# Two GroupNorm residual blocks: Gaussian-weighted channel shifts, then Hadamard channel mixing

A Trainium2 kernel in raw Bass, and a series of changes to it. Each change is traced through the code, then its result is given.

Sixteen images of 384 channels pass through `ring`, which holds 12 places, while the vector and scalar engines gather the first GroupNorm's statistics. Each of the 48 blocks of 8 channels has its own offset: up to 9 blocks whose offset stays inside the image are shifted by transposes and banded matmuls on the tensor engine, and a runtime loop under `If(active > FAST)` serves all the rest when there are more. The altered blocks are patched into `ring` and a second GroupNorm is computed. Then, for each image, the scalar engine normalises three channel tiles, the vector engine (image 0) and Pool (the others) form the sum and difference of the first and last, `high` and `low` split the operands into two fp16 parts, the tensor engine multiplies them by a 128 × 128 Hadamard matrix, and the vector engine adds the product into `ring` for the store. All order between engines comes from explicit semaphores, many of which count images.

## The inputs

The reference program's inputs, by name, type and shape:

~~~text
x: float32 [16, 384, 32, 32]
L0_conv_offset: float32 [48, 2]
~~~

## The kernel

This version passes the check below.

~~~python
import numpy as np
import concourse.bass as bass
from concourse import mybir
from contextlib import ExitStack
FP32 = mybir.dt.float32
FP16 = mybir.dt.float16
INT32 = mybir.dt.int32
ALU = mybir.AluOpType
ACT = mybir.ActivationFunctionType
AX = mybir.AxisListType
BATCH, CHANNELS, HEIGHT, WIDTH = 16, 384, 32, 32
PIXELS = HEIGHT * WIDTH
OFFSETS = 48
BIND = CHANNELS // OFFSETS
PX_SCALE = 64.0
CT = CHANNELS // 128
GROUP = CHANNELS // 32
EPS = 1e-5
TARGET = 512
ROUND = 12582912.0
FAR = 31.5
HALF_SCALE = 256.0
RING = 12
EXTRA = BATCH - RING
DEEP = 3
FAST = 9
TAPS_X, TAPS_Y = WIDTH, 6
MORE_LINKS = 33
CHUNKS = 8
LATE_PATCH = {4: (0, 1), 5: (2,), 6: (3,), 7: (4, 5)}
SUM_PAIRS = [(a, b) for a in range(CT) for b in range(CT) if abs(a - b) <= 1]
CLUSTER = 8
CLUSTERS = OFFSETS // CLUSTER
SP_CLUSTERS, ACT_CLUSTERS = (0, 1, 2), (5, 4, 3)
POOL_LOW = range(3, BATCH, 2)
G_IOTA, G_DX, G_DY, G_NEAR = 0, 48, 83, 92
G_ROW = G_NEAR + 44
G_COL = G_ROW + CHUNKS
G_EYE = G_COL + 1
G_SUM = G_EYE + 128
G_END = G_SUM + 128 * len(SUM_PAIRS)
def geometry_constants():
    g = np.zeros((128, G_END), np.float32)
    p = np.arange(128)
    yi, xi = p // WIDTH, p % WIDTH
    g[:, G_IOTA:G_IOTA + OFFSETS] = np.arange(OFFSETS)
    g[:, G_DX:G_DX + 32] = xi[:, None] - np.arange(32)[None]
    g[:, G_DX + 32:G_DX + 35] = [-1, 0, 1]
    g[:, G_DY:G_DY + 6] = yi[:, None] - np.arange(6)[None] + 1
    g[:, G_DY + 6:G_DY + 9] = [-1, 0, 1]
    g[:, G_NEAR:G_NEAR + 44] = np.abs(g[:, G_DX:G_DX + 44]) <= 1
    g[:, G_ROW:G_ROW + CHUNKS] = 4 * np.arange(CHUNKS)[None] + yi[:, None]
    g[:, G_COL] = xi
    g[:, G_EYE:G_EYE + 128] = np.eye(128)
    for n, (a, b) in enumerate(SUM_PAIRS):
        g[:, G_SUM + 128 * n:G_SUM + 128 * (n + 1)] = (128 * b + p[:, None]) // GROUP == (128 * a + p[None]) // GROUP
    return g
def hadamard_constants():
    h = np.array([[1.0]], np.float32)
    while h.shape[0] < 128:
        h = np.block([[h, h], [h, -h]])
    return np.concatenate([h, -h], axis=1).astype(np.float16)
def place_of(i):
    return (i - EXTRA) % RING
def blocks_in(u):
    return (FAST - u + DEEP - 1) // DEEP
def build(nc, x_pad, offset, geo, had, out):
    ds = bass.ds
    x1_rows = nc.dram_tensor("x1_rows", [CHANNELS, BATCH * PIXELS], FP32).ap()
    stat_rows = nc.dram_tensor("stat_rows", [CHANNELS, BATCH * 2], FP32).ap()
    gn_rows = nc.dram_tensor("gn_rows", [CHANNELS, BATCH * 2], FP32).ap()
    x_bcp = x_pad[:, PIXELS:PIXELS + CHANNELS * PIXELS].rearrange("b (t c n) -> b c t n", t=CT, c=128)
    out_v = out.rearrange("b (t c) h w -> b c t (h w)", t=CT)
    ctx = ExitStack()
    with ctx:
        def sb(name, shape, dt=FP32):
            return ctx.enter_context(nc.sbuf_tensor(name, shape, dt))
        def sem(name):
            return ctx.enter_context(nc.semaphore(name))
        ring = sb("ring", [128, CT, RING, PIXELS])
        blk = sb("blk", [128, 2 * DEEP, PIXELS])
        other_a = sb("other_a", [128, PIXELS])
        parts = sb("parts", [128, 2, 2, CT, PIXELS], FP16)
        geo_sb = sb("geo_sb", [128, G_END])
        had_sb = sb("had_sb", [128, 2, 128], FP16)
        off_sb = sb("off_sb", [128, 2 * OFFSETS])
        rank = sb("rank", [128, OFFSETS])
        scrap = sb("scrap", [128, 4])
        count_f = sb("count_f", [128, 1])
        count_i = sb("count_i", [128, 1], INT32)
        sel = sb("sel", [128, FAST, 5])
        norm = sb("norm", [128, FAST, 2])
        view = sb("view", [128, FAST, CHUNKS + 1])
        place = sb("place", [128, FAST, 3], INT32)
        rows = sb("rows", [128, OFFSETS + CLUSTERS], INT32)
        halfstat = sb("halfstat", [128, 4, CT - 1, 2, 6])
        pivot = sb("pivot", [128, BATCH])
        sums = sb("sums", [128, 2, BATCH])
        stat = sb("stat", [128, CT, BATCH, 2])
        gn = sb("gn", [128, CT, BATCH, 2])
        tmp = sb("tmp", [128, 3, CT, BATCH])
        moment = sb("moment", [128, CT, BATCH])
        blk_gn = sb("blk_gn", [128, FAST, 2])
        blk_half = sb("blk_half", [128, DEEP, 2, 6])
        blk_stat = sb("blk_stat", [128, DEEP, 2])
        early = parts[:, :, :, :, :].rearrange("p a b c d -> p (a b c d)").bitcast(FP32)
        wide = early[:, 0:OFFSETS * OFFSETS]
        flip = early[:, 0:2 * PIXELS].rearrange("p (u j c) -> p u j c", u=2, c=128)
        conv_w = early[:, OFFSETS * OFFSETS:OFFSETS * OFFSETS + FAST * TAPS_Y * TAPS_X]\
            .rearrange("p (k y x) -> p k y x", k=FAST, y=TAPS_Y)
        spare = OFFSETS * OFFSETS + FAST * TAPS_Y * TAPS_X
        px = early[:, spare:spare + 5 * OFFSETS].rearrange("p (v f) -> p v f", v=5)
        spare += 5 * OFFSETS
        wk = early[:, spare:spare + 6 * OFFSETS].rearrange("p (v f) -> p v f", v=6)
        spare += 6 * OFFSETS
        taps = early[:, spare:spare + FAST * 44].rearrange("p (k d) -> p k d", k=FAST)
        spare += FAST * 44
        place_f = early[:, spare:spare + FAST * 3].rearrange("p (k d) -> p k d", k=FAST)
        ps = [ctx.enter_context(nc.psum_tensor(f"ps{n}", [128, 2, 512], FP32)) for n in range(4)]
        load_done = [sem(f"load_done{n}") for n in range(4)]
        const_in = sem("const_in")
        dve_link = sem("dve_link")
        stat_done = sem("stat_done")
        sum_stat_done = sem("sum_stat_done")
        rank_done = sem("rank_done")
        place_done = sem("place_done")
        exp_in = sem("exp_in")
        exp_done = sem("exp_done")
        conv_w_done = sem("conv_w_done")
        sum_in = sem("sum_in")
        sum_done = sem("sum_done")
        std_in = sem("std_in")
        std_done = sem("std_done")
        gn_done = sem("gn_done")
        x_in = [sem(f"x_in{u}") for u in range(DEEP)]
        shift_in = [sem(f"shift_in{u}") for u in range(DEEP)]
        gn_in = [sem(f"gn_in{k}") for k in range(FAST)]
        centred = sem("centred")
        flipped = sem("flipped")
        flip_masked = sem("flip_masked")
        convolved = sem("convolved")
        x1_done = sem("x1_done")
        blk_stat_done = sem("blk_stat_done")
        blk_out = [sem(f"blk_out{u}") for u in range(DEEP)]
        xn_done = [sem(f"xn_done{t}") for t in range(CT)]
        mixed = [sem(f"mixed_{name}") for name in ("a", "b")]
        high_done = [sem(f"high_done_{name}") for name in ("a", "b", "w")]
        low_done = [sem(f"low_done_{name}") for name in ("a", "b", "w")]
        product_done = sem("product_done")
        result_done = sem("result_done")
        store_done = [sem(f"store_done{u}") for u in range(2)]
        reload_done = sem("reload_done")
        patch_done = sem("patch_done")
        late_patch_done = sem("late_patch_done")
        stat_patched = sem("stat_patched")
        gn_out = sem("gn_out")
        stat_out = sem("stat_out")
        more_link = sem("more_link")
        more_placed = sem("more_placed")
        more_exp_in = sem("more_exp_in")
        more_exp_done = sem("more_exp_done")
        more_conv_w = sem("more_conv_w")
        more_in = sem("more_in")
        more_centred = sem("more_centred")
        more_flipped = sem("more_flipped")
        more_masked = sem("more_masked")
        more_convolved = sem("more_convolved")
        more_ready = sem("more_ready")
        more_out = sem("more_out")
        more_patched = sem("more_patched")
        block = ctx.enter_context(nc.Block())
        def bc(ap, shape):
            return ap.broadcast_to(shape)
        def first_tile(n):
            return blk[:, n % 2, :]
        def last_tile(n):
            return blk[:, 2 + n % 2, :]
        middle = blk[:, 4, :]
        def sum_a(n):
            return blk[:, 5, :] if n % 2 == 0 else other_a[:, :]
        def mix_a(eng, n):
            eng.wait_ge(xn_done[0], n + 1)
            eng.wait_ge(xn_done[2], n + 1)
            if n >= 2:
                eng.wait_ge(low_done[0], n - 1)
            eng.tensor_tensor(sum_a(n), first_tile(n), last_tile(n), ALU.add).then_inc(mixed[0], 1)
        def mix_b(eng, n):
            eng.wait_ge(mixed[0], n + 1)
            eng.tensor_tensor(last_tile(n), first_tile(n), last_tile(n), ALU.subtract).then_inc(mixed[1], 1)
        def low(eng, n, s, source):
            eng.wait_ge(high_done[s], n + 1)
            if n >= 2:
                eng.wait_ge(product_done, CT * (n - 1))
            eng.tensor_tensor(parts[:, n % 2, 1, s, :], source, parts[:, n % 2, 0, s, :], ALU.subtract).then_inc(low_done[s], 1)
        def patch(eng, clusters, first, count, signal, ready=None):
            def row_of(n):
                return eng.value_load(rows[0:1, n:n + 1], min_val=0, max_val=CHANNELS - BIND)
            def fetch(f, row):
                tile, part = BIND * f // 128, BIND * f % 128
                eng.dma_start(ring[part:part + BIND, tile, 0:count, :],
                              x1_rows[ds(row, BIND), first * PIXELS:(first + count) * PIXELS]
                              .rearrange("c (b n) -> c b n", n=PIXELS)).then_inc(signal, 16)
            for cluster in clusters:
                members = range(CLUSTER * cluster, CLUSTER * (cluster + 1))
                if ready is None:
                    for f in members:
                        fetch(f, row_of(f))
                else:
                    with eng.If(row_of(OFFSETS + cluster) < FAST * BIND):
                        for f in members:
                            row = row_of(f)
                            with eng.If(row < FAST * BIND):
                                ready()
                                fetch(f, row)
        def fast_blocks_out(eng):
            for u in range(DEEP):
                eng.wait_ge(blk_out[u], 32 * blocks_in(u))
        def patch_kept(eng, clusters, active):
            with eng.If(active > FAST):
                eng.wait_ge(more_out, 32 * (OFFSETS - FAST))
                fast_blocks_out(eng)
                patch(eng, clusters, EXTRA, RING, more_patched)
                eng.wait_ge(more_patched, 16 * OFFSETS)
            patch(eng, clusters, EXTRA, RING, patch_done, lambda: fast_blocks_out(eng))
        @block.sync
        def _(sp):
            sp.dma_start(off_sb[:, :], bc(offset.rearrange("(a f) k -> a (f k)", a=1), [128, 2 * OFFSETS])).then_inc(const_in, 16)
            sp.dma_start(geo_sb[:, :], geo).then_inc(const_in, 16)
            sp.dma_start(had_sb[:, :, :], had.rearrange("p (s n) -> p s n", s=2)).then_inc(const_in, 16)
            for i in range(BATCH):
                if i >= 4:
                    sp.wait_ge(load_done[i % 4], 16 * (i // 4))
                if i >= RING:
                    sp.wait_ge(stat_done, i - RING + 1)
                    sp.wait_ge(sum_stat_done, i - RING + 1)
                sp.dma_start(ring[:, :, place_of(i), :], x_bcp[i]).then_inc(load_done[i % 4], 16)
            def fetch_shifted(k):
                at = sp.value_load(place[0:1, k, 2:3], min_val=1, max_val=PIXELS * (CHANNELS - BIND + 2) - 1)
                if k >= DEEP:
                    sp.wait_ge(flipped, k - DEEP + 1)
                sp.dma_start(blk[:, DEEP + k % DEEP, :],
                             x_pad[:, ds(at, BIND * PIXELS)].rearrange("b (c n) -> b c n", c=BIND)).then_inc(shift_in[k % DEEP], 16)
            def fetch_plain(k):
                at = sp.value_load(place[0:1, k, 1:2], min_val=PIXELS, max_val=PIXELS * (CHANNELS - BIND + 1))
                if k >= DEEP:
                    sp.wait_ge(blk_out[k % DEEP], 32 * (k // DEEP))
                sp.dma_start(blk[:, k % DEEP, :],
                             x_pad[:, ds(at, BIND * PIXELS)].rearrange("b (c n) -> b c n", c=BIND)).then_inc(x_in[k % DEEP], 16)
            def fetch_gn(k):
                at = sp.value_load(place[0:1, k, 0:1], min_val=0, max_val=CHANNELS - BIND)
                sp.dma_start(blk_gn[:, k, :], gn_rows[ds(at, BIND), :].rearrange("c (b k) -> b c k", k=2)).then_inc(gn_in[k], 16)
            sp.wait_ge(place_done, 1)
            for k in range(DEEP):
                fetch_shifted(k)
                fetch_plain(k)
            sp.wait_ge(gn_done, 1)
            sp.dma_start(gn_rows.rearrange("(t c) n -> c t n", t=CT), gn[:, :, :, :].rearrange("c t b k -> c t (b k)")).then_inc(gn_out, 16)
            sp.wait_ge(gn_out, 16)
            for k in range(DEEP):
                fetch_gn(k)
            for k in range(DEEP, FAST + 1):
                if k < FAST:
                    fetch_gn(k)
                    fetch_shifted(k)
                if k > DEEP:
                    fetch_plain(k - 1)
            active = sp.value_load(count_i[0:1, 0:1], min_val=0, max_val=OFFSETS)
            with sp.If(active > FAST):
                for u in range(DEEP):
                    sp.wait_ge(blk_out[u], 32 * blocks_in(u))
                with sp.Fori(FAST, OFFSETS) as k:
                    m = k - FAST
                    sp.wait_ge(more_placed, 1)
                    sp.sem_clear(more_placed)
                    c_at = sp.value_load(place[0:1, 0, 0:1], min_val=0, max_val=CHANNELS - BIND)
                    x_at = sp.value_load(place[0:1, 0, 1:2], min_val=PIXELS, max_val=PIXELS * (CHANNELS - BIND + 1))
                    s_at = sp.value_load(place[0:1, 0, 2:3], min_val=1, max_val=PIXELS * (CHANNELS - BIND + 2) - 1)
                    sp.dma_start(blk[:, 0, :], x_pad[:, ds(x_at, BIND * PIXELS)].rearrange("b (c n) -> b c n", c=BIND)).then_inc(more_in, 16)
                    sp.dma_start(blk[:, DEEP, :], x_pad[:, ds(s_at, BIND * PIXELS)].rearrange("b (c n) -> b c n", c=BIND)).then_inc(more_in, 16)
                    sp.dma_start(blk_gn[:, 0, :], gn_rows[ds(c_at, BIND), :].rearrange("c (b k) -> b c k", k=2)).then_inc(more_in, 16)
                    sp.wait_ge(more_ready, m + 1)
                    sp.dma_start(x1_rows[ds(k * BIND, BIND), :].rearrange("c (b n) -> b c n", b=BATCH), blk[:, 0, :]).then_inc(more_out, 16)
                    sp.dma_start(stat_rows[ds(c_at, BIND), :].rearrange("c (b k) -> b c k", k=2), blk_stat[:, 0, :]).then_inc(more_out, 16)
            def store(i):
                n = i - EXTRA
                sp.wait_ge(result_done, CT * (n + 1))
                if n >= 2:
                    sp.wait_ge(store_done[n % 2], 16 * (n // 2))
                sp.dma_start(out_v[i % BATCH], ring[:, :, place_of(i), :]).then_inc(store_done[n % 2], 16)
            def reload(j):
                sp.wait_ge(store_done[j % 2], 16 * (j // 2 + 1))
                sp.dma_start(ring[:, :, j, :], x_bcp[j]).then_inc(reload_done, 16)
            patch_kept(sp, SP_CLUSTERS, active)
            for n in range(BATCH):
                if n == EXTRA:
                    reload(n - 1)
                store(n + EXTRA)
                if 1 <= n < EXTRA:
                    reload(n - 1)
                if n in LATE_PATCH:
                    if n == min(LATE_PATCH):
                        with sp.If(active > FAST):
                            sp.wait_ge(reload_done, 16 * EXTRA)
                            patch(sp, range(CLUSTERS), 0, EXTRA, more_patched)
                            sp.wait_ge(more_patched, 16 * 2 * OFFSETS)
                    patch(sp, LATE_PATCH[n], 0, EXTRA, late_patch_done, lambda: sp.wait_ge(reload_done, 16 * EXTRA))
            for u in range(2):
                sp.wait_ge(store_done[u], 16 * (BATCH // 2))
        @block.gpsimd
        def _(pool):
            def leave(k, u):
                c_at = pool.value_load(place[0:1, k, 0:1], min_val=0, max_val=CHANNELS - BIND)
                pool.wait_ge(x1_done, k + 1)
                pool.dma_start(x1_rows[BIND * k:BIND * (k + 1), :].rearrange("c (b n) -> b c n", b=BATCH), blk[:, u, :]).then_inc(blk_out[u], 16)
                pool.wait_ge(blk_stat_done, k + 1)
                pool.dma_start(stat_rows[ds(c_at, BIND), :].rearrange("c (b k) -> b c k", k=2), blk_stat[:, u, :]).then_inc(blk_out[u], 16)
            pool.wait_ge(rank_done, 1)
            pool.wait_ge(place_done, 1)
            pool.wait_ge(stat_out, 16)
            for k in range(FAST):
                leave(k, k % DEEP)
            active = pool.value_load(count_i[0:1, 0:1], min_val=0, max_val=OFFSETS)
            fast_blocks_out(pool)
            with pool.If(active > FAST):
                pool.wait_ge(more_out, 32 * (OFFSETS - FAST))
            pool.dma_start(stat[:, :, :, :].rearrange("p t b k -> p t (b k)"),
                          stat_rows.rearrange("(t c) n -> c t n", t=CT)).then_inc(stat_patched, 16)
            for s in range(2):
                pool.wait_ge(high_done[s], 1)
            for n in range(1, BATCH):
                mix_a(pool, n)
                mix_b(pool, n)
                if n in POOL_LOW:
                    low(pool, n, 2, middle)
        @block.scalar
        def _(act):
            act.wait_ge(exp_in, 1)
            act.activation(taps[:, :, :], taps[:, :, :], ACT.Exp, scale=-2.0).then_inc(exp_done, 1)
            for i in range(BATCH):
                act.wait_ge(load_done[i % 4], 16 * (i // 4 + 1))
                image = ring[:, CT - 1, place_of(i), :]
                if i >= 2:
                    act.wait_ge(sum_stat_done, i - 1)
                unused = [ps[2 * (i % 2) + n][:, :, :].rearrange("p a n -> p (a n)") for n in range(2)]
                act.activation(pivot[:, i:i + 1], image[:, 0:1], ACT.Copy)
                act.activation(unused[0], image, ACT.Identity,
                               bias=image[:, 0:1], scale=-1.0, accum_out=sums[:, 0, i:i + 1])
                act.activation(unused[1], image, ACT.Square,
                               bias=image[:, 0:1], scale=-1.0, accum_out=sums[:, 1, i:i + 1]).then_inc(sum_stat_done, 1)
            act.wait_ge(std_in, 1)
            act.activation(tmp[:, 1, :, :], tmp[:, 1, :, :], ACT.Sqrt).then_inc(std_done, 1)
            def centre(k, u):
                act.wait_ge(shift_in[u], 16 * (k // DEEP + 1))
                act.wait_ge(gn_in[k], 16)
                act.activation(blk[:, DEEP + u, :], blk[:, DEEP + u, :], ACT.Identity,
                               bias=blk_gn[:, k, 0:1], scale=1.0).then_inc(centred, 1)
            act.wait_ge(gn_done, 1)
            act.dma_start(stat_rows.rearrange("(t c) n -> c t n", t=CT), stat[:, :, :, :].rearrange("c t b k -> c t (b k)")).then_inc(stat_out, 16)
            for k in range(FAST):
                centre(k, k % DEEP)
            active = act.value_load(count_i[0:1, 0:1], min_val=0, max_val=OFFSETS)
            with act.If(active > FAST):
                with act.Fori(FAST, OFFSETS) as k:
                    m = k - FAST
                    act.wait_ge(more_exp_in, m + 1)
                    act.activation(taps[:, 0:1, :], taps[:, 0:1, :], ACT.Exp, scale=-2.0).then_inc(more_exp_done, 1)
                    act.wait_ge(more_in, 48 * m + 48)
                    act.activation(blk[:, DEEP, :], blk[:, DEEP, :], ACT.Identity,
                                   bias=blk_gn[:, 0, 0:1], scale=1.0).then_inc(more_centred, 1)
            patch_kept(act, ACT_CLUSTERS, active)
            act.wait_ge(std_in, 2)
            act.activation(tmp[:, 1, :, :], tmp[:, 1, :, :], ACT.Sqrt).then_inc(std_done, 1)
            act.wait_ge(gn_done, 2)
            def normalise(n, t, target):
                i = n + EXTRA
                act.activation(target, ring[:, t, place_of(i), :], ACT.Identity,
                               bias=gn[:, t, i % BATCH, 1:2], scale=gn[:, t, i % BATCH, 0:1]).then_inc(xn_done[t], 1)
            def outer_tiles(n):
                if n == RING:
                    act.wait_ge(late_patch_done, 16 * FAST)
                if n >= 2:
                    act.wait_ge(mixed[1], n - 1)
                normalise(n, 0, first_tile(n))
                if n >= 2:
                    act.wait_ge(low_done[1], n - 1)
                normalise(n, 2, last_tile(n))
            def middle_tile(n):
                if n >= 1:
                    act.wait_ge(low_done[2], n)
                normalise(n, 1, middle)
                if n >= 2:
                    act.wait_ge(product_done, CT * (n - 1))
                act.wait_ge(xn_done[1], n + 1)
                high(n, 2, middle)
            def high_a(n):
                act.wait_ge(mixed[0], n + 1)
                high(n, 0, sum_a(n))
            def high_b(n):
                act.wait_ge(mixed[1], n + 1)
                high(n, 1, last_tile(n))
            def high(n, s, source):
                act.activation(parts[:, n % 2, 0, s, :], source, ACT.Copy).then_inc(high_done[s], 1)
            act.wait_ge(patch_done, 16 * FAST)
            outer_tiles(0)
            middle_tile(0)
            for n in range(BATCH):
                if n == 0:
                    high_a(n)
                if n + 1 < BATCH:
                    outer_tiles(n + 1)
                if n > 0:
                    high_a(n)
                high_b(n)
                if n + 1 < BATCH:
                    middle_tile(n + 1)
        @block.tensor
        def _(pe):
            pe.wait_ge(const_in, 48)
            def group_sums(turn):
                for step in range(2):
                    pe.wait_ge(sum_in, 2 * turn + step + 1)
                    for n, (a, b) in enumerate(SUM_PAIRS):
                        last = pe.matmul(ps[0][:, step, BATCH * a:BATCH * (a + 1)],
                                         geo_sb[:, G_SUM + 128 * n:G_SUM + 128 * (n + 1)],
                                         stat[:, b, :, 0] if step == 0 else moment[:, b, :],
                                         start=(n == 0), stop=(n == len(SUM_PAIRS) - 1))
                    last.then_inc(sum_done, 1)
            group_sums(0)
            pe.wait_ge(gn_done, 1)
            pe.wait_ge(conv_w_done, 1)
            eye = geo_sb[:, G_EYE:G_EYE + 128]
            def transpose_block(pixels, shifted):
                for j in range(CHUNKS):
                    last = pe.transpose(pixels[:, j // 4, 128 * (j % 4):128 * (j % 4 + 1)],
                                        shifted[:, 128 * j:128 * (j + 1)], eye)
                return last
            def convolve_block(sums, pixels, weights):
                for bank in range(2):
                    seen = 16 * bank
                    for j in range(3 * bank, 3 * bank + 5):
                        lo = max(4 * j - 1, 16 * bank)
                        hi = min(4 * j + 5, 16 * bank + 16)
                        for a, b in ((lo, seen), (seen, hi)):
                            if a < b:
                                last = pe.matmul(sums[:, bank, 32 * (a - 16 * bank):32 * (b - 16 * bank)],
                                                 pixels[:, j, :], weights[:, a - (4 * j - 1):b - (4 * j - 1), :],
                                                 start=(j == 3 * bank), stop=(j == 3 * bank + 4 and b == hi))
                        seen = hi
                return last
            def transposes(k):
                pe.wait_ge(centred, k + 1)
                if k >= 2:
                    pe.wait_ge(flip_masked, k - 1)
                transpose_block(ps[k % 2], blk[:, DEEP + k % DEEP, :]).then_inc(flipped, 1)
            def convolve(k):
                pe.wait_ge(flip_masked, k + 1)
                if k >= 2:
                    pe.wait_ge(x1_done, k - 1)
                convolve_block(ps[2 + k % 2], flip[:, k % 2], conv_w[:, k]).then_inc(convolved, 1)
            transposes(0)
            for k in range(FAST):
                if k + 1 < FAST:
                    transposes(k + 1)
                convolve(k)
            pe.wait_ge(rank_done, 1)
            active = pe.value_load(count_i[0:1, 0:1], min_val=0, max_val=OFFSETS)
            with pe.If(active > FAST):
                pe.wait_ge(x1_done, FAST)
                with pe.Fori(FAST, OFFSETS) as k:
                    m = k - FAST
                    pe.wait_ge(more_centred, m + 1)
                    transpose_block(ps[0], blk[:, DEEP, :]).then_inc(more_flipped, 1)
                    pe.wait_ge(more_masked, m + 1)
                    pe.wait_ge(more_conv_w, m + 1)
                    convolve_block(ps[2], flip[:, 1], conv_w[:, 0]).then_inc(more_convolved, 1)
            group_sums(1)
            operands = (((2, 0), (0, 0)), ((2, 1), (0, 0)), ((2, 0), (1, 0)))
            for n in range(BATCH):
                for m in range(CT):
                    if CT * n + m >= 4:
                        pe.wait_ge(result_done, CT * n + m - 3)
                    sums = ps[(CT * n + m) % 4]
                    for at, (s, sign) in enumerate(operands[m]):
                        pe.wait_ge(low_done[s], n + 1)
                        for h in range(2):
                            for part in range(2):
                                last = pe.matmul(sums[:, h, :], had_sb[:, sign, :],
                                                 parts[:, n % 2, part, s, 512 * h:512 * (h + 1)],
                                                 start=(at == 0 and part == 0), stop=(at == 1 and part == 1))
                    last.then_inc(product_done, 1)
        @block.vector
        def _(dve):
            links = [0]
            def link(ins):
                links[0] += 1
                ins.then_inc(dve_link, 1)
                dve.wait_ge(dve_link, links[0])
            dve.wait_ge(const_in, 48)
            iota = geo_sb[:, G_IOTA:G_IOTA + OFFSETS]
            off_v = off_sb[:, :].rearrange("p (f k) -> p k f", k=2)
            o, rnd = wk[:, 0:2, :], px[:, 1:3, :]
            link(dve.tensor_scalar(o, off_v, PX_SCALE, 64.0, ALU.mult, ALU.min))
            link(dve.tensor_scalar(o, o, -64.0, None, ALU.max))
            link(dve.tensor_scalar(wk[:, 2:4, :], o, ROUND, None, ALU.add))
            link(dve.tensor_scalar(rnd, wk[:, 2:4, :], ROUND, None, ALU.subtract))
            link(dve.tensor_tensor(px[:, 3:5, :], o, rnd, ALU.subtract))
            dve.tensor_copy(px[:, 0, :], iota)
            link(dve.tensor_tensor(wk[:, 4:6, :], rnd, rnd, ALU.mult))
            link(dve.tensor_scalar(wk[:, 4:6, :], wk[:, 4:6, :], FAR * FAR, None, ALU.is_lt))
            link(dve.tensor_tensor(wk[:, 0, :], wk[:, 4, :], wk[:, 5, :], ALU.mult))
            link(dve.tensor_reduce(count_f[:, :], wk[:, 0, :], AX.X, ALU.add))
            dve.tensor_copy(count_i[:, :], count_f[:, :])
            link(dve.scalar_tensor_tensor(wk[:, 1, :], wk[:, 0, :], -float(OFFSETS), iota, ALU.mult, ALU.add))
            wide_v = wide.rearrange("p (f g) -> p f g", f=OFFSETS)
            full = [128, OFFSETS, OFFSETS]
            link(dve.tensor_tensor(wide_v, bc(wk[:, 1:2, :], full),
                                   bc(wk[:, 1, :].rearrange("p (f o) -> p f o", o=1), full), ALU.is_lt))
            link(dve.tensor_reduce(rank[:, :], wide_v, AX.X, ALU.add))
            link(dve.tensor_scalar(wk[:, 0, :], rank[:, :], float(BIND), None, ALU.mult))
            link(dve.tensor_reduce(wk[:, 1, 0:CLUSTERS], wk[:, 0, :].rearrange("p (a b) -> p a b", b=CLUSTER), AX.X, ALU.min))
            dve.tensor_copy(rows[:, 0:OFFSETS], wk[:, 0, :])
            dve.tensor_copy(rows[:, OFFSETS:], wk[:, 1, 0:CLUSTERS]).then_inc(rank_done, 1)
            def slot_parameters(slot_ids, n, link, placed, exp_in, exp_done, exp_count, weighed):
                keep = slice(0, n)
                shape = [128, n, OFFSETS]
                hit = wide[:, 0:n * OFFSETS].rearrange("p (k f) -> p k f", k=n)
                pick = wide[:, n * OFFSETS:2 * n * OFFSETS].rearrange("p (k f) -> p k f", k=n)
                rank_v = rank[:, :].rearrange("p (o f) -> p o f", o=1)
                link(dve.tensor_tensor(hit, bc(rank_v, shape), bc(slot_ids, shape), ALU.is_equal))
                for v in range(5):
                    link(dve.tensor_tensor(pick, hit, bc(px[:, v:v + 1, :], shape), ALU.mult))
                    link(dve.tensor_reduce(sel[:, keep, v], pick, AX.X, ALU.add))
                f, dx, dy = sel[:, keep, 0:1], sel[:, keep, 1:2], sel[:, keep, 2:3]
                link(dve.tensor_scalar(place_f[:, keep, 0:1], f, float(BIND), None, ALU.mult))
                link(dve.tensor_scalar(place_f[:, keep, 1:2], f, float(BIND * PIXELS), float(PIXELS), ALU.mult, ALU.add))
                link(dve.scalar_tensor_tensor(place_f[:, keep, 2:3], dy, -float(WIDTH), dx, ALU.mult, ALU.subtract))
                link(dve.tensor_scalar(place_f[:, keep, 2:3], place_f[:, keep, 2:3], 1.0 - PIXELS, PIXELS - 1.0, ALU.max, ALU.min))
                link(dve.tensor_tensor(place_f[:, keep, 2:3], place_f[:, keep, 2:3], place_f[:, keep, 1:2], ALU.add))
                dve.tensor_copy(place[:, keep, :], place_f[:, keep, :]).then_inc(placed, 1)
                link(dve.tensor_tensor(taps[:, keep, 0:35], bc(geo_sb[:, G_DX:G_DX + 35].rearrange("p (o d) -> p o d", o=1), [128, n, 35]),
                                       bc(sel[:, keep, 3:4], [128, n, 35]), ALU.add))
                link(dve.tensor_tensor(taps[:, keep, 35:44], bc(geo_sb[:, G_DY:G_DY + 9].rearrange("p (o d) -> p o d", o=1), [128, n, 9]),
                                       bc(sel[:, keep, 4:5], [128, n, 9]), ALU.add))
                dve.tensor_tensor(taps[:, keep, :], taps[:, keep, :], taps[:, keep, :], ALU.mult).then_inc(exp_in, 1)
                link(dve.tensor_tensor(view[:, keep, 0:CHUNKS], bc(geo_sb[:, G_ROW:G_ROW + CHUNKS].rearrange("p (o d) -> p o d", o=1), [128, n, CHUNKS]),
                                       bc(dy, [128, n, CHUNKS]), ALU.subtract))
                link(dve.tensor_tensor(view[:, keep, CHUNKS:], bc(geo_sb[:, G_COL:G_COL + 1].rearrange("p (o d) -> p o d", o=1), [128, n, 1]),
                                       dx, ALU.subtract))
                link(dve.tensor_scalar(view[:, keep, :], view[:, keep, :], 15.5, None, ALU.subtract))
                link(dve.tensor_tensor(view[:, keep, :], view[:, keep, :], view[:, keep, :], ALU.mult))
                link(dve.tensor_scalar(view[:, keep, :], view[:, keep, :], 256.0, None, ALU.is_lt))
                link(dve.tensor_tensor(view[:, keep, 0:CHUNKS], view[:, keep, 0:CHUNKS], bc(view[:, keep, CHUNKS:], [128, n, CHUNKS]), ALU.mult))
                dve.wait_ge(exp_done, exp_count)
                link(dve.tensor_tensor(taps[:, keep, :], taps[:, keep, :],
                                       bc(geo_sb[:, G_NEAR:G_NEAR + 44].rearrange("p (o d) -> p o d", o=1), [128, n, 44]), ALU.mult))
                link(dve.tensor_reduce(norm[:, keep, 0:1], taps[:, keep, 32:35], AX.X, ALU.add))
                link(dve.tensor_reduce(norm[:, keep, 1:2], taps[:, keep, 41:44], AX.X, ALU.add))
                link(dve.reciprocal(norm[:, keep, :], norm[:, keep, :]))
                link(dve.tensor_tensor(taps[:, keep, 0:32], taps[:, keep, 0:32], bc(norm[:, keep, 0:1], [128, n, 32]), ALU.mult))
                link(dve.tensor_tensor(taps[:, keep, 35:41], taps[:, keep, 35:41], bc(norm[:, keep, 1:2], [128, n, 6]), ALU.mult))
                link(dve.tensor_tensor(conv_w[:, keep, :, :],
                                       bc(taps[:, keep, 35:41].rearrange("p k (y o) -> p k y o", o=1), [128, n, 6, 32]),
                                       bc(taps[:, keep, 0:32].rearrange("p k (o x) -> p k o x", o=1), [128, n, 6, 32]), ALU.mult))
                dve.tensor_copy(norm[:, keep, :], norm[:, keep, :]).then_inc(weighed, 1)
            def slot_ids(k, n):
                return geo_sb[:, ds(G_IOTA + k, n)].rearrange("p (k o) -> p k o", o=1)
            slot_parameters(slot_ids(0, FAST), FAST, link, place_done, exp_in, exp_done, 1, conv_w_done)
            def combine(i):
                dve.wait_ge(stat_done, i + 1)
                for t in range(CT - 1):
                    last = dve.bn_aggr(stat[:, t, i, :], halfstat[:, i % 4, t, :, :].rearrange("p h s -> p (h s)"))
                return last
            for i in range(BATCH):
                dve.wait_ge(load_done[i % 4], 16 * (i // 4 + 1))
                for t in range(CT - 1):
                    for h in range(2):
                        last = dve.bn_stats(halfstat[:, i % 4, t, h, :], ring[:, t, place_of(i), 512 * h:512 * (h + 1)])
                last.then_inc(stat_done, 1)
                if i >= 1:
                    combine(i - 1)
            link(combine(BATCH - 1))
            dve.wait_ge(sum_stat_done, BATCH)
            deviation, second_moment = tmp[:, 1, 0, :], tmp[:, 2, 0, :]
            link(dve.tensor_scalar(deviation, sums[:, 0, :], 1.0 / PIXELS, None, ALU.mult))
            dve.tensor_tensor(stat[:, CT - 1, :, 0], pivot[:, :], deviation, ALU.subtract)
            link(dve.tensor_tensor(second_moment, deviation, deviation, ALU.mult))
            link(dve.scalar_tensor_tensor(stat[:, CT - 1, :, 1], sums[:, 1, :], 1.0 / PIXELS, second_moment, ALU.mult, ALU.subtract))
            def groupnorm(turn, second):
                mean = stat[:, :, :, 0]
                var = stat[:, :, :, 1]
                dve.memset(scrap[:, 0:1], 0.0).then_inc(sum_in, 1)
                dve.wait_ge(sum_done, 2 * turn + 1)
                group_mean, variance, rstd = (tmp[:, n, :, :] for n in range(3))
                def summed(step):
                    return ps[0][:, step, 0:CT * BATCH].rearrange("p (t b) -> p t b", t=CT)
                link(dve.tensor_scalar(group_mean, summed(0), 1.0 / GROUP, None, ALU.mult))
                link(dve.tensor_tensor(moment[:, :, :], mean, group_mean, ALU.subtract))
                link(dve.tensor_tensor(moment[:, :, :], moment[:, :, :], moment[:, :, :], ALU.mult))
                dve.tensor_tensor(moment[:, :, :], moment[:, :, :], var, ALU.add).then_inc(sum_in, 1)
                dve.wait_ge(sum_done, 2 * turn + 2)
                dve.tensor_scalar(variance, summed(1), 1.0 / GROUP, EPS, ALU.mult, ALU.add).then_inc(std_in, 1)
                dve.wait_ge(std_done, turn + 1)
                link(dve.reciprocal(rstd, variance))
                first, other = gn[:, :, :, 0], gn[:, :, :, 1]
                if not second:
                    dve.tensor_scalar(first, group_mean, -1.0, None, ALU.mult)
                    link(dve.tensor_copy(other, rstd))
                else:
                    link(dve.tensor_scalar(first, rstd, HALF_SCALE, None, ALU.mult))
                    link(dve.scalar_tensor_tensor(other, group_mean, -1.0, first, ALU.mult, ALU.mult))
                dve.memset(scrap[:, 1:2], 0.0).then_inc(gn_done, 1)
            groupnorm(0, False)
            def mask_pixels(pixels, shifted, k):
                return dve.tensor_tensor(pixels, shifted[:, :, :].rearrange("p a (j c) -> p (a j) c", c=128),
                                         bc(view[:, k, 0:CHUNKS].rearrange("p (j o) -> p j o", o=1), [128, CHUNKS, 128]), ALU.mult)
            def add_displaced(x1, sums, rstd):
                return dve.scalar_tensor_tensor(x1, sums[:, :, :].rearrange("p a n -> p (a n)"), rstd, x1, ALU.mult, ALU.add)
            def mask_block(k):
                dve.wait_ge(flipped, k + 1)
                if k >= 2:
                    dve.wait_ge(convolved, k - 1)
                mask_pixels(flip[:, k % 2], ps[k % 2], k).then_inc(flip_masked, 1)
            def add_block(k):
                u = k % DEEP
                dve.wait_ge(convolved, k + 1)
                dve.wait_ge(x_in[u], 16 * (k // DEEP + 1))
                add_displaced(blk[:, u, :], ps[2 + k % 2], blk_gn[:, k, 1:2]).then_inc(x1_done, 1)
                dve.wait_ge(x1_done, k + 1)
                for h in range(2):
                    last = dve.bn_stats(blk_half[:, u, h, :], blk[:, u, 512 * h:512 * (h + 1)])
                link(last)
                dve.bn_aggr(blk_stat[:, u, :], blk_half[:, u, :, :].rearrange("p h s -> p (h s)")).then_inc(blk_stat_done, 1)
            mask_block(0)
            for k in range(FAST):
                if k + 1 < FAST:
                    mask_block(k + 1)
                add_block(k)
            active = dve.value_load(count_i[0:1, 0:1], min_val=0, max_val=OFFSETS)
            with dve.If(active > FAST):
                dve.wait_ge(convolved, FAST)
                for u in range(DEEP):
                    dve.wait_ge(blk_out[u], 32 * blocks_in(u))
                with dve.Fori(FAST, OFFSETS) as k:
                    m = k - FAST
                    step = [0]
                    def more(ins):
                        step[0] += 1
                        ins.then_inc(more_link, 1)
                        dve.wait_ge(more_link, MORE_LINKS * m + step[0])
                    slot_parameters(slot_ids(k, 1), 1, more, more_placed, more_exp_in, more_exp_done, m + 1, more_conv_w)
                    dve.wait_ge(more_flipped, m + 1)
                    mask_pixels(flip[:, 1], ps[0], 0).then_inc(more_masked, 1)
                    dve.wait_ge(more_convolved, m + 1)
                    more(add_displaced(blk[:, 0, :], ps[2], blk_gn[:, 0, 1:2]))
                    for h in range(2):
                        last = dve.bn_stats(blk_half[:, 0, h, :], blk[:, 0, 512 * h:512 * (h + 1)])
                    more(last)
                    dve.memset(scrap[:, 2:3], 0.0)
                    dve.bn_aggr(blk_stat[:, 0, :], blk_half[:, 0, :, :].rearrange("p h s -> p (h s)")).then_inc(more_ready, 1)
                    dve.wait_ge(more_out, 32 * m + 32)
                    dve.memset(scrap[:, 3:4], 0.0)
                    assert step[0] == MORE_LINKS, step[0]
            dve.wait_ge(stat_patched, 16)
            groupnorm(1, True)
            def result(n, m):
                i = n + EXTRA
                dve.wait_ge(product_done, CT * n + m + 1)
                dve.scalar_tensor_tensor(ring[:, m, place_of(i), :], ps[(CT * n + m) % 4][:, :, :].rearrange("p a n -> p (a n)"),
                                         1.0 / (HALF_SCALE * float(np.sqrt(TARGET))), ring[:, m, place_of(i), :],
                                         ALU.mult, ALU.add).then_inc(result_done, 1)
            mix_a(dve, 0)
            mix_b(dve, 0)
            low(dve, 0, 2, middle)
            for n in range(BATCH):
                low(dve, n, 0, sum_a(n))
                if n >= 1:
                    result(n - 1, 1)
                low(dve, n, 1, last_tile(n))
                if n >= 1:
                    result(n - 1, 2)
                if n + 1 < BATCH and n + 1 not in POOL_LOW:
                    low(dve, n + 1, 2, middle)
                result(n, 0)
            for m in range(1, CT):
                result(BATCH - 1, m)
def kernel(x, L0_conv_offset):
    import concourse.bacc as bacc
    from concourse.bass_utils import run_bass_kernel_spmd
    x = np.ascontiguousarray(x)
    x_pad = np.zeros((BATCH, (CHANNELS + 2) * PIXELS), x.dtype)
    x_pad[:, PIXELS:PIXELS * (CHANNELS + 1)] = x.reshape(BATCH, -1)
    arrays = {"x_pad": x_pad, "offset": np.ascontiguousarray(L0_conv_offset),
              "geo": geometry_constants(), "had": hadamard_constants()}
    nc = bacc.Bacc("TRN2", target_bir_lowering=False, num_devices=1)
    args = [nc.dram_tensor(name, a.shape, mybir.dt.from_np(a.dtype), kind="ExternalInput").ap() for name, a in arrays.items()]
    out = nc.dram_tensor("out", (BATCH, CHANNELS, HEIGHT, WIDTH), FP32, kind="ExternalOutput").ap()
    build(nc, *args, out)
    r = run_bass_kernel_spmd(nc, [arrays], core_ids=[0])
    return r.results[0]["out"]
~~~

## The check

Each version is built for the chip and then run in the instruction-level simulator with its race detector on. The run must end, and the outputs must be finite and agree with the reference within bounds. A version can fail by a data race (a PSUM bank conflict among them), a semaphore race, a deadlock, NaN or inf, wrong values, a read of memory that it has not written, or a refusal by the build. The simulator fills memory that was never written with NaN and refuses most reads of bytes that still belong to an earlier tile.

## Change 1, to the kernel above

~~~diff
--- before.py
+++ after.py
@@ -79,18 +79,21 @@
             return ctx.enter_context(nc.semaphore(name))
         ring = sb("ring", [128, CT, RING, PIXELS])
         blk = sb("blk", [128, 2 * DEEP, PIXELS])
-        other_a = sb("other_a", [128, PIXELS])
         parts = sb("parts", [128, 2, 2, CT, PIXELS], FP16)
         geo_sb = sb("geo_sb", [128, G_END])
         had_sb = sb("had_sb", [128, 2, 128], FP16)
         off_sb = sb("off_sb", [128, 2 * OFFSETS])
+        px = sb("px", [128, 5, OFFSETS])
+        wk = sb("wk", [128, 6, OFFSETS])
         rank = sb("rank", [128, OFFSETS])
         scrap = sb("scrap", [128, 4])
         count_f = sb("count_f", [128, 1])
         count_i = sb("count_i", [128, 1], INT32)
         sel = sb("sel", [128, FAST, 5])
+        taps = sb("taps", [128, FAST, 44])
         norm = sb("norm", [128, FAST, 2])
         view = sb("view", [128, FAST, CHUNKS + 1])
+        place_f = sb("place_f", [128, FAST, 3])
         place = sb("place", [128, FAST, 3], INT32)
         rows = sb("rows", [128, OFFSETS + CLUSTERS], INT32)
         halfstat = sb("halfstat", [128, 4, CT - 1, 2, 6])
@@ -108,14 +111,6 @@
         flip = early[:, 0:2 * PIXELS].rearrange("p (u j c) -> p u j c", u=2, c=128)
         conv_w = early[:, OFFSETS * OFFSETS:OFFSETS * OFFSETS + FAST * TAPS_Y * TAPS_X]\
             .rearrange("p (k y x) -> p k y x", k=FAST, y=TAPS_Y)
-        spare = OFFSETS * OFFSETS + FAST * TAPS_Y * TAPS_X
-        px = early[:, spare:spare + 5 * OFFSETS].rearrange("p (v f) -> p v f", v=5)
-        spare += 5 * OFFSETS
-        wk = early[:, spare:spare + 6 * OFFSETS].rearrange("p (v f) -> p v f", v=6)
-        spare += 6 * OFFSETS
-        taps = early[:, spare:spare + FAST * 44].rearrange("p (k d) -> p k d", k=FAST)
-        spare += FAST * 44
-        place_f = early[:, spare:spare + FAST * 3].rearrange("p (k d) -> p k d", k=FAST)
         ps = [ctx.enter_context(nc.psum_tensor(f"ps{n}", [128, 2, 512], FP32)) for n in range(4)]
         load_done = [sem(f"load_done{n}") for n in range(4)]
         const_in = sem("const_in")
@@ -175,15 +170,13 @@
             return blk[:, n % 2, :]
         def last_tile(n):
             return blk[:, 2 + n % 2, :]
-        middle = blk[:, 4, :]
-        def sum_a(n):
-            return blk[:, 5, :] if n % 2 == 0 else other_a[:, :]
+        middle, sum_a = blk[:, 4, :], blk[:, 5, :]
         def mix_a(eng, n):
             eng.wait_ge(xn_done[0], n + 1)
             eng.wait_ge(xn_done[2], n + 1)
-            if n >= 2:
-                eng.wait_ge(low_done[0], n - 1)
-            eng.tensor_tensor(sum_a(n), first_tile(n), last_tile(n), ALU.add).then_inc(mixed[0], 1)
+            if n >= 1:
+                eng.wait_ge(low_done[0], n)
+            eng.tensor_tensor(sum_a, first_tile(n), last_tile(n), ALU.add).then_inc(mixed[0], 1)
         def mix_b(eng, n):
             eng.wait_ge(mixed[0], n + 1)
             eng.tensor_tensor(last_tile(n), first_tile(n), last_tile(n), ALU.subtract).then_inc(mixed[1], 1)
@@ -325,13 +318,11 @@
                 pool.wait_ge(more_out, 32 * (OFFSETS - FAST))
             pool.dma_start(stat[:, :, :, :].rearrange("p t b k -> p t (b k)"),
                           stat_rows.rearrange("(t c) n -> c t n", t=CT)).then_inc(stat_patched, 16)
-            for s in range(2):
-                pool.wait_ge(high_done[s], 1)
             for n in range(1, BATCH):
+                if n in POOL_LOW:
+                    low(pool, n, 2, middle)
                 mix_a(pool, n)
                 mix_b(pool, n)
-                if n in POOL_LOW:
-                    low(pool, n, 2, middle)
         @block.scalar
         def _(act):
             act.wait_ge(exp_in, 1)
@@ -394,7 +385,7 @@
                 high(n, 2, middle)
             def high_a(n):
                 act.wait_ge(mixed[0], n + 1)
-                high(n, 0, sum_a(n))
+                high(n, 0, sum_a)
             def high_b(n):
                 act.wait_ge(mixed[1], n + 1)
                 high(n, 1, last_tile(n))
@@ -474,7 +465,7 @@
                     pe.wait_ge(more_conv_w, m + 1)
                     convolve_block(ps[2], flip[:, 1], conv_w[:, 0]).then_inc(more_convolved, 1)
             group_sums(1)
-            operands = (((2, 0), (0, 0)), ((2, 1), (0, 0)), ((2, 0), (1, 0)))
+            operands = (((0, 0), (2, 0)), ((0, 0), (2, 1)), ((2, 0), (1, 0)))
             for n in range(BATCH):
                 for m in range(CT):
                     if CT * n + m >= 4:
@@ -672,7 +663,7 @@
             mix_b(dve, 0)
             low(dve, 0, 2, middle)
             for n in range(BATCH):
-                low(dve, n, 0, sum_a(n))
+                low(dve, n, 0, sum_a)
                 if n >= 1:
                     result(n - 1, 1)
                 low(dve, n, 1, last_tile(n))
~~~

This change drops `other_a` and makes `sum_a` one buffer, gives `px`, `wk`, `taps` and `place_f` tensors of their own, moves Pool's `low` ahead of its mixes without the opening `high_done` waits, and reorders `operands`. Two things are to be checked: whether every read of `sum_a` for one image ends before `mix_a` overwrites it, and whether the waits of Pool's new order form no cycle.

`sum_a` is `blk[:, 5, :]` for all 16 images and is read twice per image, by `high(n, 0, sum_a)` and `low(dve, n, 0, sum_a)`. That `low` waits for `high_done[0]` at n + 1 and then raises `low_done[0]` to n + 1. `mix_a` waits for `low_done[0]` at n, so both reads for image n - 1 have ended.

Pool's `low` for n waits for `middle_tile(n)`, which follows `high_b(n - 1)` and so needs no mix still to run, and for the products of image n - 2. `mix_a` for n needs `outer_tiles(n)` and the vector `low` for n - 1; vector work ahead of that needs `low_done[2]` at most n - 1, already supplied. No circle closes.

The `mixed` counts start on the vector engine and continue on Pool. Pool's first `mix_a` waits for `low_done[0]` at 1, raised behind `mix_b(dve, 0)` on a queue that the Trainium skill (PSUM — Partial Sum Buffer) calls strict FIFO. Pool's increments therefore follow the vector engine's. The swapped `operands` each keep their own `low_done[s]` wait. The four new tensors take 3,804 bytes per partition, less than the 4,096 that `other_a` gave back.

Verdict: it passes the check.

Result: the version passed the check.

## Change 2, to the kernel above

~~~diff
--- before.py
+++ after.py
@@ -32,7 +32,7 @@
 CLUSTER = 8
 CLUSTERS = OFFSETS // CLUSTER
 SP_CLUSTERS, ACT_CLUSTERS = (0, 1, 2), (5, 4, 3)
-POOL_LOW = range(3, BATCH, 2)
+POOL_LOW = ()
 G_IOTA, G_DX, G_DY, G_NEAR = 0, 48, 83, 92
 G_ROW = G_NEAR + 44
 G_COL = G_ROW + CHUNKS
~~~

This change empties `POOL_LOW`, so that the vector engine runs `low` on `middle` for every image and Pool's image loop runs only `mix_a` and `mix_b`. Two things are to be checked: whether each added `low(dve, n + 1, 2, middle)` can have its `high_done[2]` and `product_done` waits met by work not queued behind it, and whether `low_done[2]` still rises once per image in order.

`n + 1 not in POOL_LOW` is now always true, so iteration n of the vector loop, for n up to 14, runs `low(dve, n + 1, 2, middle)` just before `result(n, 0)`. It waits for `high_done[2]` at n + 2, raised in `middle_tile(n + 1)`. The scalar engine gets there through `outer_tiles(n + 1)`, `high_a(n)` and `high_b(n)`, which need the mixes up to n and `low_done[1]` at n. Pool's `mix_a` for n needs `low_done[0]` at n - 1, and `middle_tile(n + 1)` needs `low_done[2]` at n + 1. The vector queue holds all of these in earlier iterations. The `product_done` wait is for 3n, which `result(n - 1, 2)` ahead of it already required. Image 12's `late_patch_done` wait needs no result past the first 24.

`low_done[2]` now rises only from the vector queue: once for image 0 and once in each of iterations 0 to 14, so 16 times. From image 1 on, each `high` on `middle` follows a wait for the previous count, so the value n + 1 means image n. Pool keeps its opening `high_done` waits ahead of its `mixed` increments.

Verdict: it passes the check.

Result: the version passed the check.

## Change 3, to the kernel above

~~~diff
--- before.py
+++ after.py
@@ -474,7 +474,7 @@
                     pe.wait_ge(more_conv_w, m + 1)
                     convolve_block(ps[2], flip[:, 1], conv_w[:, 0]).then_inc(more_convolved, 1)
             group_sums(1)
-            operands = (((2, 0), (0, 0)), ((2, 1), (0, 0)), ((2, 0), (1, 0)))
+            operands = (((0, 0), (2, 0)), ((0, 0), (2, 1)), ((2, 0), (1, 0)))
             for n in range(BATCH):
                 for m in range(CT):
                     if CT * n + m >= 4:
~~~

This change swaps the two operands in the first two entries of `operands`, so that those products start with part 0 and finish with part 2. Two things are to be checked: whether each matmul still follows a `low_done` wait covering the `parts` slices it reads, and whether the `start` and `stop` flags still open and close each sum in `ps` correctly.

Each entry of `operands` is a list of (s, sign) pairs, and the loop runs `pe.wait_ge(low_done[s], n + 1)` with the pair's own s before its four matmuls. `low` for s had waited for `high_done[s]` at n + 1, so that count covers part 0 and part 1 of `parts[:, n % 2, part, s, ...]`. Products 0 and 1 still wait for `low_done[0]` and `low_done[2]`. Only the last matmul raises `product_done`, so no engine can depend on which wait came first. The slices are rewritten for image n + 2 only after `product_done` reaches 3(n + 1).

`start` depends on `at == 0 and part == 0` and `stop` on `at == 1 and part == 1`, both on position and not on s. Each h fills its own 512-column bank of `ps`, so every bank gets one opening matmul, two adding ones and one closing one. The `result_done` wait at 3n + m - 3 comes before the opening. The sign moves with its pair: `(2, 1)` still subtracts the middle tile in product 1. The sums hold the same terms.

Verdict: it passes the check.

Result: the version passed the check.

## Change 4, to the kernel above

~~~diff
--- before.py
+++ after.py
@@ -84,13 +84,17 @@
         geo_sb = sb("geo_sb", [128, G_END])
         had_sb = sb("had_sb", [128, 2, 128], FP16)
         off_sb = sb("off_sb", [128, 2 * OFFSETS])
+        px = sb("px", [128, 5, OFFSETS])
+        wk = sb("wk", [128, 6, OFFSETS])
         rank = sb("rank", [128, OFFSETS])
         scrap = sb("scrap", [128, 4])
         count_f = sb("count_f", [128, 1])
         count_i = sb("count_i", [128, 1], INT32)
         sel = sb("sel", [128, FAST, 5])
+        taps = sb("taps", [128, FAST, 44])
         norm = sb("norm", [128, FAST, 2])
         view = sb("view", [128, FAST, CHUNKS + 1])
+        place_f = sb("place_f", [128, FAST, 3])
         place = sb("place", [128, FAST, 3], INT32)
         rows = sb("rows", [128, OFFSETS + CLUSTERS], INT32)
         halfstat = sb("halfstat", [128, 4, CT - 1, 2, 6])
@@ -108,14 +112,6 @@
         flip = early[:, 0:2 * PIXELS].rearrange("p (u j c) -> p u j c", u=2, c=128)
         conv_w = early[:, OFFSETS * OFFSETS:OFFSETS * OFFSETS + FAST * TAPS_Y * TAPS_X]\
             .rearrange("p (k y x) -> p k y x", k=FAST, y=TAPS_Y)
-        spare = OFFSETS * OFFSETS + FAST * TAPS_Y * TAPS_X
-        px = early[:, spare:spare + 5 * OFFSETS].rearrange("p (v f) -> p v f", v=5)
-        spare += 5 * OFFSETS
-        wk = early[:, spare:spare + 6 * OFFSETS].rearrange("p (v f) -> p v f", v=6)
-        spare += 6 * OFFSETS
-        taps = early[:, spare:spare + FAST * 44].rearrange("p (k d) -> p k d", k=FAST)
-        spare += FAST * 44
-        place_f = early[:, spare:spare + FAST * 3].rearrange("p (k d) -> p k d", k=FAST)
         ps = [ctx.enter_context(nc.psum_tensor(f"ps{n}", [128, 2, 512], FP32)) for n in range(4)]
         load_done = [sem(f"load_done{n}") for n in range(4)]
         const_in = sem("const_in")
~~~

This change gives `px`, `wk`, `taps` and `place_f` SBUF tensors of their own instead of slices of `early`, and keeps `other_a`. Two things are to be checked: whether all the SBUF tensors together fit in the bytes a partition offers, and whether `wide`, `flip` and `conv_w`, which stay in `early`, are finished with before `high` and `low` write `parts`.

`px`, `wk`, `taps` and `place_f` need 960, 1,152, 1,584 and 108 bytes per partition: 3,804 that formerly lay inside `parts`. `ring` takes 147,456, `blk` 24,576, `other_a` 4,096, `parts` 24,576, `geo_sb` 4,676, `had_sb` 512 and `off_sb` 384, together 206,276. `parts` does not shrink when slices leave it. The remaining tensors declared up to and including `gn` take 2,460, so 212,540 bytes are spoken for when `tmp` is reached.

A partition has about 208 KiB of usable bytes: the Trainium skill (SBUF — State Buffer) subtracts 16 KiB of descriptor scratch from 224 KiB. That leaves at most about 450, and `tmp`, 144 FP32 values, wants 576. `tmp = sb("tmp", [128, 3, CT, BATCH])` cannot be placed, with `moment` and the `blk_` statistics still to come.

The reuse of `early` is in order: the first write of `parts`, `high(0, 2, middle)`, stands behind `act.wait_ge(gn_done, 2)`, and the vector engine raises that after its last use of `wide`, `flip` and `conv_w` and after waiting for the convolutions. The build ends before this matters.

Verdict: the build refuses it.

Result: the version was refused by the build.

~~~text
AssertionError: ran out of SBUF while allocating tensor tmp (dt.float32[128, 3, 3, 16]); need 576B, have 64B (base=229280, top=229344)
  line 693, in kernel: build(nc, *args, out)
  line 105, in build: tmp = sb("tmp", [128, 3, CT, BATCH])
  line 77, in sb: return ctx.enter_context(nc.sbuf_tensor(name, shape, dt))
~~~

## Change 5, on top of change 1

~~~diff
--- before.py
+++ after.py
@@ -90,10 +90,8 @@
         count_f = sb("count_f", [128, 1])
         count_i = sb("count_i", [128, 1], INT32)
         sel = sb("sel", [128, FAST, 5])
-        taps = sb("taps", [128, FAST, 44])
         norm = sb("norm", [128, FAST, 2])
         view = sb("view", [128, FAST, CHUNKS + 1])
-        place_f = sb("place_f", [128, FAST, 3])
         place = sb("place", [128, FAST, 3], INT32)
         rows = sb("rows", [128, OFFSETS + CLUSTERS], INT32)
         halfstat = sb("halfstat", [128, 4, CT - 1, 2, 6])
@@ -111,6 +109,14 @@
         flip = early[:, 0:2 * PIXELS].rearrange("p (u j c) -> p u j c", u=2, c=128)
         conv_w = early[:, OFFSETS * OFFSETS:OFFSETS * OFFSETS + FAST * TAPS_Y * TAPS_X]\
             .rearrange("p (k y x) -> p k y x", k=FAST, y=TAPS_Y)
+        spare = OFFSETS * OFFSETS + FAST * TAPS_Y * TAPS_X
+        px = early[:, spare:spare + 5 * OFFSETS].rearrange("p (v f) -> p v f", v=5)
+        spare += 5 * OFFSETS
+        wk = early[:, spare:spare + 6 * OFFSETS].rearrange("p (v f) -> p v f", v=6)
+        spare += 6 * OFFSETS
+        taps = early[:, spare:spare + FAST * 44].rearrange("p (k d) -> p k d", k=FAST)
+        spare += FAST * 44
+        place_f = early[:, spare:spare + FAST * 3].rearrange("p (k d) -> p k d", k=FAST)
         ps = [ctx.enter_context(nc.psum_tensor(f"ps{n}", [128, 2, 512], FP32)) for n in range(4)]
         load_done = [sem(f"load_done{n}") for n in range(4)]
         const_in = sem("const_in")
@@ -318,11 +324,13 @@
                 pool.wait_ge(more_out, 32 * (OFFSETS - FAST))
             pool.dma_start(stat[:, :, :, :].rearrange("p t b k -> p t (b k)"),
                           stat_rows.rearrange("(t c) n -> c t n", t=CT)).then_inc(stat_patched, 16)
+            for s in range(2):
+                pool.wait_ge(high_done[s], 1)
             for n in range(1, BATCH):
+                mix_a(pool, n)
+                mix_b(pool, n)
                 if n in POOL_LOW:
                     low(pool, n, 2, middle)
-                mix_a(pool, n)
-                mix_b(pool, n)
         @block.scalar
         def _(act):
             act.wait_ge(exp_in, 1)
~~~

This change puts `px`, `wk`, `taps` and `place_f` back into `early`, restores Pool's opening `high_done` waits, and runs Pool's `low` after its mixes, with `sum_a` still one buffer. Two things are to be checked: whether Pool's waits, `low_done[0]` in `mix_a` included, can all be met in the new order, and whether the last use of the `early` slices precedes every write of `parts`.

Pool's queue ends with the two opening waits, then `mix_a`, `mix_b` and, for odd n from 3, `low(pool, n, 2, middle)`. The opening waits need `high_a(0)` and `high_b(0)`, which use only the vector engine's mixes of image 0. `mix_a` for n waits for `low_done[0]` at n, from the vector `low` on image n - 1; its `high_a(n - 1)` needs the previous mix. Ahead of it on the vector queue, `result(n - 2, 0)` needs `low_done[2]` at n - 1, and any Pool `low` for n - 2 was queued before. Pool's `low` for n needs `middle_tile(n)`, behind `high_b(n - 1)`, and the products of image n - 2. `outer_tiles(n)` and `middle_tile(n)` wait for no mix, `low` or product later than image n - 1, so no circle closes.

The four names are bound to columns 4032 to 4982 of the 6144 in `early`, past `wide` and `conv_w`. Their last use is no later than `slot_parameters`, which waits for the scalar engine's `Exp` on `taps`. `parts` is first written by `high(0, 2, middle)`, after `act.wait_ge(gn_done, 2)`, which the vector engine raises at the end of `groupnorm(1, True)`. Each `low` follows its `high_done`.

Verdict: it passes the check.

Result: the version passed the check.
